# A change to a kernel

A Trainium2 kernel in raw Bass. Each change is traced through the code before it is run; then its result is given, and at the end why.

## The inputs

The reference program's inputs, by name, type and shape:

~~~text
x: float32 [6144, 128]
adj: int32 [6144, 6144]
L0_gnn_input: float32 [6144, 128]
L0_gnn_weight: float32 [128, 128]
L1_gnn_attn: float32 [256, 1]
L2_gnn_W: float32 [128, 128]
L2_gnn_a: float32 [256, 1]
L3_gnn_Ws: float32 [128, 128]
L3_gnn_a: float32 [256, 1]
~~~

## The kernel

This version passes the check below. Parts that the changes do not touch are left out, as marked.

~~~python
import concourse.bass as bass
from concourse import mybir
# ... lines 3 to 9 stand in the diff
T = N // P
BANK = 512
CH = N // BANK
TPC = BANK // P
LAYERS = 4
SLOPE = 0.2
EPS = 1e-5
PENALTY = [-1e30, -1e9, -9e15, -9e15]
SCALE = [1.0 / 0.07, 1.0, 1.0, 1.0]
def general_path(nc, r, adj_d, x_d, inp_d, out_d):
    X, H, HT, VAL, COL, ADJ, PEN = r.region
    E, QT, PT = HT, H, PEN
# ... lines 22 to 27 left out
    def sp(eng):
        eng.dma_start(x3(X), row_major(x_d)).then_inc(g["x_loaded"], 16)
        eng.dma_start(x3(VAL), row_major(inp_d)).then_inc(g["x_loaded"], 16)
        for L in range(LAYERS):
            with eng.Fori(0, T) as t:
                eng.wait_ge(g["penalty_ready"], t + (L * T + 1))
                eng.dma_start(ADJ[:, :].rearrange("p (o j) -> p o j", o=1).bitcast(I32),
                              adj_v[:, bass.ds(t, 1), :]).then_inc(g["adj_loaded"], 16)
        eng.wait_ge(g["row_done"], LAYERS * T)
        eng.dma_start(row_major(out_d), x3(X)).then_inc(g["stored"], 16)
        eng.wait_ge(g["stored"], 16)
    def vector(eng):
        n = [0]
        def link(ins):
            n[0] += 1
            ins.then_inc(g["vector_step"], 1)
            eng.wait_ge(g["vector_step"], n[0])
        nc.vector.memset(r.scrap[:], 0.0).then_inc(g["penalty_ready"], 1)
        eng.wait_ge(g["x_loaded"], 32)
        evac = 0
        for L in range(LAYERS):
# ... lines 49 to 55 left out
            nc.vector.reduce_sum(r.var[:], x3(PEN), AX.X).then_inc(g["var_ready"], 1)
            eng.wait_ge(g["std_ready"], L + 1)
            link(nc.vector.reciprocal(r.rstd[:], r.std[:]))
            nc.vector.scalar_tensor_tensor(out=h, in0=h, scalar=0.0, in1=r.rstd[:].unsqueeze(2).to_broadcast((P, T, D)),
                                           op0=ALU.max, op1=ALU.mult).then_inc(g["h_ready"], 1)
            for c in range(CH):
                eng.wait_ge(g["psum_filled"], evac + 1)
                nc.vector.tensor_copy(HT[:, c * BANK:(c + 1) * BANK], r.ps[c % 4][:, :]).then_inc(g["psum_emptied"], 1)
                evac += 1
            if L == 0:
                for dst in (QT, COL):
                    for c in range(CH):
                        eng.wait_ge(g["psum_filled"], evac + 1)
                        nc.vector.tensor_copy(dst[:, c * BANK:(c + 1) * BANK], r.ps[c % 4][:, :]).then_inc(g["psum_emptied"], 1)
                        evac += 1
            else:
                for t in range(T):
# ... lines 73 to 75 left out
                    nc.vector.tensor_copy(r.score[:, t, :], r.ps[t % 4][:, D:D + 2]).then_inc(g["psum_emptied"], 1)
                    evac += 1
                for c in range(CH):
                    eng.wait_ge(g["psum_filled"], evac + 1)
                    nc.vector.tensor_copy(COL[:, c * BANK:(c + 1) * BANK], r.ps[c % 4][:, :]).then_inc(g["psum_emptied"], 1)
# ... lines 81 to 86 left out
            with eng.Fori(0, T) as t:
                k = [0]
                def step(ins):
                    k[0] += 1
                    ins.then_inc(g["vector_step"], 1)
                    eng.wait_ge(g["vector_step"], t * per + (base + k[0]))
                eng.wait_ge(g["adj_loaded"], t * 16 + 16 * (L * T + 1))
                nc.vector.tensor_scalar(PEN[:, :], ADJ[:, :].bitcast(I32), 0.0, PENALTY[L], ALU.is_le, ALU.mult).then_inc(g["penalty_ready"], 1)
# ... lines 95 to 105 left out
                nc.vector.tensor_scalar(E[:, :], E[:, :], r.rowmax[:, 0:1], SCALE[L], ALU.subtract, ALU.mult).then_inc(g["masked"], 1)
# ... lines 107 to 110 left out
                nc.vector.tensor_tensor(xt, xt, r.agg[:].rearrange("p (o d) -> p o d", o=1), ALU.add).then_inc(g["row_done"], 1)
                assert k[0] == per
            n[0] = base + T * per
    def scalar(eng):
        eng.wait_ge(r.eps_ready, 1)
        for L in range(LAYERS):
            eng.wait_ge(g["var_ready"], L + 1)
            nc.scalar.activation(r.std[:], r.var[:], ACT.Sqrt, bias=r.eps[:, 0:1], scale=1.0 / D).then_inc(g["std_ready"], 1)
            with eng.Fori(0, T) as t:
                if L == 0:
                    for c in range(CH):
                        eng.wait_ge(g["score_filled"], t * CH + (c + 1))
                        nc.scalar.copy(E[:, c * BANK:(c + 1) * BANK], r.ps[c % 4][:, :]).then_inc(g["scores_ready"], 1)
                eng.wait_ge(g["masked"], t + (L * T + 1))
                nc.scalar.activation(E[:, :], E[:, :], ACT.Exp, accum_out=r.z[:, 0:1]).then_inc(g["probs_ready"], 1)
                for c in range(CH):
                    eng.wait_ge(g["probs_turned"], t * CH + (L * T * CH + c + 1))
                    nc.scalar.copy(PT[:, c * BANK:(c + 1) * BANK], r.ps[c % 4][:, :]).then_inc(g["turned_copied"], 1)
    def tensor(eng):
# ... lines 130 to 134 left out
        for L in range(LAYERS):
            eng.wait_ge(g["h_ready"], L + 1)
            if L:
                eng.wait_ge(g["turned_copied"], L * T * CH)
            for c in range(CH):
                fill(filled + 1)
                for q in range(TPC):
                    t = c * TPC + q
                    last = nc.tensor.transpose(r.ps[c % 4][:, q * P:(q + 1) * P], x3(H)[:, t, :], r.ident[:])
                last.then_inc(g["psum_filled"], 1)
                filled += 1
            eng.wait_ge(g["psum_emptied"], filled)
            if L == 0:
                for c in range(CH):
                    fill(filled + 1)
                    nc.tensor.matmul(r.ps[c % 4][:, :], r.w0[:], HT[:, c * BANK:(c + 1) * BANK], start=True, stop=True).then_inc(g["psum_filled"], 1)
                    filled += 1
                for c in range(CH):
                    fill(filled + 1)
                    for q in range(TPC):
                        last = nc.tensor.transpose(r.ps[c % 4][:, q * P:(q + 1) * P], x3(VAL)[:, c * TPC + q, :], r.ident[:])
                    last.then_inc(g["psum_filled"], 1)
                    filled += 1
            else:
                for t in range(T):
                    fill(filled + 1)
                    lo = D if L == 1 else 0
                    nc.tensor.matmul(r.ps[t % 4][:, lo:D + 2], HT[:, t * P:(t + 1) * P], r.wext[L][:, lo:D + 2], start=True, stop=True).then_inc(g["psum_filled"], 1)
                    filled += 1
                for c in range(CH):
                    fill(filled + 1)
                    nc.tensor.matmul(r.ps[c % 4][:, :], r.target_rep[L][:], HT[:, c * BANK:(c + 1) * BANK], start=True, stop=True).then_inc(g["psum_filled"], 1)
                    filled += 1
            eng.wait_ge(g["psum_emptied"], filled)
            with eng.Fori(0, T) as t:
                if L == 0:
                    eng.wait_ge(g["query_ready"], t + 1)
                    for c in range(CH):
                        if c >= 4:
                            eng.wait_ge(g["scores_ready"], t * CH + (c - 3))
                        nc.tensor.matmul(r.ps[c % 4][:, :], r.query[:], COL[:, c * BANK:(c + 1) * BANK], start=True, stop=True).then_inc(g["score_filled"], 1)
                eng.wait_ge(g["probs_ready"], t + (L * T + 1))
                for c in range(CH):
                    if c >= 4:
                        eng.wait_ge(g["turned_copied"], t * CH + (L * T * CH + c - 3))
                    for q in range(TPC):
                        b = c * TPC + q
                        last = nc.tensor.transpose(r.ps[c % 4][:, q * P:(q + 1) * P], E[:, b * P:(b + 1) * P], r.ident[:])
                    last.then_inc(g["probs_turned"], 1)
                eng.wait_ge(g["turned_copied"], t * CH + (L * T * CH + CH))
                for b in range(T):
                    last = nc.tensor.matmul(r.ps[4][:, 0:D], PT[:, b * P:(b + 1) * P], values(L)[:, b, :], start=(b == 0), stop=(b == T - 1))
                last.then_inc(g["aggregated"], 1)
    return sp, vector, scalar, tensor
SEG = 3
# ... lines 190 to 196 stand in the diff
REC = 144
# ... lines 198 to 204 stand in the diff
GROUP = 3
def chunk_tiles(c):
    t0, n, k = CHUNKS[c]
    return [t for t in range(t0, t0 + n) if t < SLOT_TILES[0]]
# ... lines 209 to 218 stand in the diff
    at = [0]
    def take(start, size):
        assert start + size <= 7 * N, (start, size)
        return A[:, start:start + size]
    adjb = [take(i * N, N).bitcast(I32) for i in range(3)]
    mask_w = SEG * (SW + FOUND) // 2
    mask = [take(3 * N + i * mask_w, mask_w).bitcast(BF16).rearrange("p (s w) -> p s w", s=SEG) for i in range(2)]
    o = 3 * N + 2 * mask_w
    rec = take(o, T * REC).rearrange("p (t c) -> p t c", t=T)
    o_inp = o + T * REC
    inp = take(o_inp, T * ROW0).rearrange("p (t c) -> p t c", t=T)
# ... lines 230 to 239 stand in the diff
    o += 2 * GROUP * D
    htb = [take(o + i * GROUP * D, GROUP * D) for i in range(2)]
    o += 2 * GROUP * D
    assert o <= o_inp
    o = o_inp + T * ROW0
    prod = take(o, CAP * D)
    ZW = ZT * P
    s_row, m_row = take(o, ZW), take(o + ZW, ZW)
    db = [take(o + (2 + i) * ZW, ZW) for i in range(3)]
# ... lines 249 to 255 stand in the diff
        eng.dma_start(rec[:, :, 0:D], row_major(x_d)).then_inc(f["x_loaded"], 16)
        eng.dma_start(inp[:, :, 0:D], row_major(inp_d)).then_inc(f["inp_loaded"], 16)
        with eng.Fori(0, T // 3 - 1) as i:
            for b in range(3):
                eng.wait_ge(f["mask_made"], i * (3 * SEG) + (b + 1) * SEG)
                eng.dma_start(adjb[b].rearrange("p (o j) -> p o j", o=1),
                              adj_v[:, bass.ds(i * 3 + (b + 3), 1), :]).then_inc(f["adj_loaded%d" % b], 16)
        eng.wait_ge(f["place_ready"], 1)
        eng.dma_start(row_major(tab_d[0]), inp).then_inc(f["table0_written"], 16)
# ... lines 265 to 272 stand in the diff
        eng.memset(r.tri[:], 1.0).then_inc(f["pool_step"], 1)
        eng.wait_ge(f["pool_step"], 1)
        eng.affine_select(out=r.tri[:], in_=r.tri[:], compare_op=ALU.is_gt, fill=0.0, base=0,
                          pattern=[[1, P]], channel_multiplier=-1).then_inc(f["tri_ready"], 1)
        eng.wait_ge(f["place_ready"], 1)
        for t in range(T):
            nc.gpsimd.indirect_dma_start(out=rec_d[:, :], out_offset=bass.IndirectOffsetOnAxis(ap=r.place[:, t:t + 1], axis=0),
                                         in_=rec[:, t, :], in_offset=None).then_inc(f["rec_scattered"], 16)
        for L in range(LAYERS):
            if L == 0:
# ... lines 283 to 294 stand in the diff
                    for s in range(k):
                        w = (i * k + s) * width
# ... lines 297 to 312 stand in the diff
    def vector(eng):
        n = [0]
        def link(ins):
            n[0] += 1
            ins.then_inc(f["vector_step"], 1)
            eng.wait_ge(f["vector_step"], n[0])
        V = nc.vector
# ... lines 320 to 325 stand in the diff
        for b in range(2):
            V.memset(mask[b][:, :, SW:], 1.0).then_inc(f["mask_free"], 1)
        with eng.Fori(0, T // 2) as i:
            for b in range(2):
                eng.wait_ge(f["mask_made"], i * (2 * SEG) + (b + 1) * SEG)
                V.memset(r.scrap[:], 0.0)
                eng.sem_clear(f["search_step"])
                k = [0]
                def step(ins, w=1):
                    k[0] += w
                    ins.then_inc(f["search_step"], w)
                    eng.wait_ge(f["search_step"], k[0])
                for s in range(SEG):
                    last = V.max_index(r.found[:, s * FOUND:(s + 1) * FOUND], r.ones_needle[:], mask[b][:, s, :])
                step(last)
                V.tensor_tensor(r.number[:], r.found[:], r.seg_base[:], ALU.add).then_inc(f["mask_free"], 1)
                eng.wait_ge(f["mask_free"], i * 2 + (b + 3))
# ... lines 343 to 347 left out
        eng.wait_ge(f["mask_made"], T * SEG)
        eng.wait_ge(f["id_ready"], 1)
# ... lines 350 to 353 left out
        for i in range(CLASSES):
            deg = CLASSES - 1 - i
            last = V.tensor_scalar(r.ind[:, i, :], r.deg[:], float(deg), None, ALU.is_ge if i == 0 else ALU.is_equal)
# ... lines 357 to 362 left out
        V.memset(r.scrap[:], 0.0).then_inc(f["classes_ready"], 1)
        eng.wait_ge(f["ranks_ready"], 1)
# ... lines 365 to 367 left out
        link(V.tensor_tensor_scan(out=r.cum[:], data0=r.onesrow[:], data1=r.tot[:], initial=0.0, op0=ALU.mult, op1=ALU.add))
# ... lines 369 to 373 left out
        V.tensor_copy(r.flag[:], r.bad2[:, 1:2]).then_inc(f["flag_ready"], 1)
# ... lines 375 to 382 left out
        link(V.tensor_copy(r.highf[:], r.high[:]))
        eng.wait_ge(f["inp_loaded"], 16)
        eng.wait_ge(f["x_loaded"], 16)
        link(V.scalar_tensor_tensor(out=inp[:, :, D], in0=r.lowf[:], scalar=float(T), in1=r.highf[:], op0=ALU.mult, op1=ALU.add))
        V.tensor_copy(r.place[:], inp[:, :, D]).then_inc(f["place_ready"], 1)
        eng.wait_ge(f["rec_loaded"], 16)
        nb = recp[:, :, REC_NB:REC_NB + SLOTS]
# ... lines 390 to 395 stand in the diff
            t0, m, k = CHUNKS[c]
            for t in range(t0, t0 + m):
                last = V.bn_stats(r.bn[:, t, :], xp[:, t, :])
            link(last)
# ... lines 400 to 422 stand in the diff
                pr = prod[:, 0:m * k * D].rearrange("p (t k d) -> p t k d", t=m, k=k)
                link(V.tensor_tensor(pr, rows[:, :, :, 0:D], q, ALU.mult))
                V.tensor_copy(r.index[:, t0:t0 + m, 0:k], rows[:, :, :, D]).then_inc(f["places_ready"], 1)
                link(V.reduce_sum(e, pr, AX.X))
            else:
                link(V.tensor_tensor(e, rows[:, :, :, D + 1], vals[L][:, t0:t0 + m, D].unsqueeze(2).to_broadcast((P, m, k)), ALU.add))
                link(V.scalar_tensor_tensor(out=e, in0=e, scalar=SLOPE, in1=e, op0=ALU.mult, op1=ALU.max))
            link(V.tensor_tensor(e, e, r.pen[:, t0:t0 + m, 0:k], ALU.add))
# ... lines 431 to 445 stand in the diff
                link(V.tensor_tensor(r.mx[:, 0:m], r.mx[:, 0:m], r.has[:, t0:t0 + m], ALU.mult))
            link(V.tensor_tensor(e, e, r.mx[:, 0:m].unsqueeze(2).to_broadcast((P, m, k)), ALU.mult))
            for s in range(k):
                for i in range(m):
                    last = V.scalar_tensor_tensor(out=xp[:, t0 + i, :], in0=rows[:, i, s, 0:D], scalar=ef[:, i * k + s:i * k + s + 1],
# ... lines 451 to 501 stand in the diff
                finish_norm(L + 1, NC - 1)
    def scalar(eng):
        S = nc.scalar
        eng.wait_ge(f["mask_free"], 2)
        with eng.Fori(0, T // 6) as i:
            for u in range(6):
                eng.wait_ge(f["adj_loaded%d" % (u % 3)], i * 32 + (16 * (u // 3) + 16))
                eng.wait_ge(f["mask_free"], i * 6 + (u + 1))
# ... lines 510 to 525 stand in the diff
                        h = vals[1][:, t, 0:D] if s == 1 else hb[G % 2][:, q, :]
# ... lines 527 to 540 stand in the diff
                    hi = ROW if s else D
                    src = r.ps[2 + G % 2][:, 0:len(ts) * ROW].rearrange("p (t w) -> p t w", w=ROW)[:, :, lo:hi]
                    dst = (vals[s] if s else q_or_v)[:, ts[0]:ts[0] + len(ts), lo:hi]
                    if s == 1 and ts[0] >= ZERO_T:
                        q = (ts[0] - ZERO_T) * P
                        S.copy(s_row[:, q:q + len(ts) * P], r.ps[5][:, 0:len(ts) * P])
                    S.copy(dst, src).then_inc(f["projected_copied"], 1)
        def mean(n, L):
            eng.wait_ge(f["mean_summed"], n)
            if n > 1:
                eng.wait_ge(f["chunk_done"], L * NC)
# ... lines 552 to 558 stand in the diff
                std(0, c + 1)
            project(0, c)
        for L in range(LAYERS):
            if L != 1:
# ... lines 563 to 580 stand in the diff
                        dense_exp(DENSE[c][-1])
            if L < LAYERS - 1:
                project(L + 1, NC - 1)
    def tensor(eng):
        M = nc.tensor
        eng.wait_ge(f["tri_ready"], 1)
        eng.wait_ge(f["classes_ready"], 1)
        CT = CLASSES * T
        ind = r.ind[:, :, :].rearrange("p c t -> p (c t)")
# ... lines 590 to 600 stand in the diff
                    for q, t in enumerate(groups[i]):
                        h = vals[1][:, t, 0:D] if s == 1 else hb[G % 2][:, q, :]
# ... lines 603 to 609 stand in the diff
                        eng.wait_ge(f["projected_copied"], G - 1)
                    if s == 1 and ts[0] >= ZERO_T:
                        if ts[0] > ZERO_T:
                            eng.wait_ge(f["projected_copied"], G)
                        M.matmul(r.ps[5][:, 0:len(ts) * P], r.source_rep[:], htb[G % 2][:, 0:len(ts) * P], start=True, stop=True)
                    for q, t in enumerate(ts):
                        lhs = htb[G % 2][:, q * P:(q + 1) * P]
                        o = q * ROW
                        if s == 0:
                            last = M.matmul(r.ps[2 + G % 2][:, o:o + D], lhs, r.w0[:], start=True, stop=True)
                        else:
                            lo = D if s == 1 else 0
                            last = M.matmul(r.ps[2 + G % 2][:, o + lo:o + ROW], lhs, r.wext[s][:, lo:ROW], start=True, stop=True)
                    last.then_inc(f["projected"], 1)
# ... lines 624 to 626 left out
        for L in range(LAYERS):
            if L != 1:
                if L == 0:
                    eng.wait_ge(f["inp_loaded"], 16)
                else:
                    eng.wait_ge(f["projected_copied"], (L + 1) * NG)
                v = inp if L == 0 else vals[L]
                if L == 2:
                    eng.wait_ge(f["chunk_done"], 2 * NC)
# ... lines 636 to 641 stand in the diff
                if L == 1:
                    for j in DENSE[c]:
# ... lines 644 to 659 stand in the diff
class Names:
    pass
def semaphores(nc, ctx, prefix, names):
    return {name: ctx.enter_context(nc.semaphore(prefix + name)) for name in names.split()}
def setup(nc, r, w0_d, attn_d, w2_d, a2_d, w3_d, a3_d):
    def sp(eng):
        eng.dma_start(r.w0[:], w0_d).then_inc(r.weights_loaded, 16)
        for k in range(2):
            eng.dma_start(r.wext[1][:, D + k:D + k + 1], attn_d[k * D:(k + 1) * D, :]).then_inc(r.weights_loaded, 16)
        for L, w, a in ((2, w2_d, a2_d), (3, w3_d, a3_d)):
            eng.dma_start(r.wext[L][:, 0:D], w).then_inc(r.weights_loaded, 16)
            eng.dma_start(r.arow[L][:], a.rearrange("n o -> (o n)").partition_broadcast(P)).then_inc(r.weights_loaded, 16)
    def gpsimd(eng):
        eng.memset(r.ident[:], 0.0).then_inc(r.ident_ready, 1)
        eng.wait_ge(r.ident_ready, 1)
        eng.affine_select(out=r.ident[:], in_=r.ident[:], compare_op=ALU.not_equal, fill=1.0, base=0,
                          pattern=[[-1, P]], channel_multiplier=1).then_inc(r.weights_ready, 1)
    def vector(eng):
# ... lines 678 to 680 left out
        for L in (2, 3):
            for k in range(2):
                nc.vector.tensor_tensor(r.wa[:], r.wext[L][:, 0:D], r.arow[L][:, k * D:(k + 1) * D], ALU.mult).then_inc(r.setup_step, 1)
                n += 1
                eng.wait_ge(r.setup_step, n)
                nc.vector.reduce_sum(r.wext[L][:, D + k:D + k + 1], r.wa[:], AX.X).then_inc(r.setup_step, 1)
                n += 1
                eng.wait_ge(r.setup_step, n)
        for L in (1, 2, 3):
            last = nc.vector.tensor_copy(r.target_rep[L][:], r.wext[L][:, D + 1:D + 2].to_broadcast((P, P)))
            last.then_inc(r.weights_ready, 1)
        nc.vector.tensor_copy(r.source_rep[:], r.wext[1][:, D:D + 1].to_broadcast((P, P))).then_inc(r.weights_ready, 1)
# ... lines 693 to 696 left out
def gnn_kernel(nc, x, adj, inp, w0, attn, w2, a2, w3, a3, out):
    ctx = ExitStack()
    with ctx:
        def sb(name, shape, dt=F32):
            return ctx.enter_context(nc.sbuf_tensor(name, shape, dt))
        def dram(name, shape):
            return nc.dram_tensor(name, shape, F32, kind="Internal").ap()
# ... lines 704 to 710 stand in the diff
        r.w0 = sb("w0", [P, D])
        r.wext = [None] + [sb(f"wext{L}", [P, D + 2]) for L in (1, 2, 3)]
        r.arow = [None, None] + [sb(f"arow{L}", [P, 2 * D]) for L in (2, 3)]
        r.target_rep = [None] + [sb(f"target_rep{L}", [P, P]) for L in (1, 2, 3)]
        r.wa, r.ident, r.query, r.agg = (sb(n, [P, P]) for n in ("wa", "ident", "query", "agg"))
        r.eps, r.scrap, r.rowmax, r.negmax, r.z, r.rz = (sb(n, [P, 1]) for n in ("eps", "scrap", "rowmax", "negmax", "z", "rz"))
# ... lines 717 to 723 stand in the diff
        r.seg_base, r.number, r.number2 = (sb(n, [P, SEG * FOUND]) for n in ("seg_base", "number", "number2"))
        r.found = sb("found", [P, SEG * FOUND], U32)
        r.best = sb("best", [P, 2 * FOUND])
        r.cnt = sb("cnt", [P, T, SEG])
        r.deg, r.posf, r.lowf, r.highf, r.has, r.empty, r.shift = (sb(n, [P, T]) for n in ("deg", "posf", "lowf", "highf", "has", "empty", "shift"))
        r.own_id, r.posi, r.low, r.high, r.place, r.own_p = (sb(n, [P, T], I32) for n in ("own_id", "posi", "low", "high", "place", "own_p"))
        r.ind = sb("ind", [P, CLASSES, T])
        r.tot, r.cum, r.onesrow = (sb(n, [P, CLASSES * T]) for n in ("tot", "cum", "onesrow"))
        r.caps, r.over = (sb(n, [P, CLASSES]) for n in ("caps", "over"))
        r.flag = sb("flag", [P, 1], I32)
        r.index0, r.index = (sb(n, [P, T, SLOTS], I32) for n in ("index0", "index"))
        r.pen = sb("pen", [P, T, SLOTS])
        r.bn = sb("bn", [P, T, 6])
        r.mv = sb("mv", [P, T, 2])
# ... lines 738 to 751 stand in the diff
                               "psum_filled psum_emptied query_ready score_filled scores_ready masked probs_ready probs_turned turned_copied aggregated")
        setup_sp, setup_pool, setup_dve = setup(nc, r, w0, attn, w2, a2, w3, a3)
        g_sp, g_dve, g_act, g_pe = general_path(nc, r, adj, x, inp, out)
        f_sp, f_pool, f_dve, f_act, f_pe = fast_path(nc, r, adj, x, inp, out, rec_d, tab_d)
        block = ctx.enter_context(nc.Block())
        def otherwise(eng, program):
            eng.wait_ge(r.fast["stored"], 16 * T)
# ... lines 759 to 800 left out
~~~

## The check

Each version is built for the chip and then run in the instruction-level simulator with its race detector on. The run must end, and the outputs must be finite and agree with the reference within bounds. A version can fail by a data race, a semaphore race, a deadlock, NaN or inf, wrong values, a read of memory that it has not written, or a refusal by the build. The simulator fills memory that was never written with NaN and refuses most reads of bytes that still belong to an earlier tile.

## Change 1, to the kernel above

~~~diff
--- before.py
+++ after.py
@@ -3,7 +3,6 @@
 from contextlib import ExitStack
 F32, I32, U32, BF16 = mybir.dt.float32, mybir.dt.int32, mybir.dt.uint32, mybir.dt.bfloat16
 ALU, ACT, AX = mybir.AluOpType, mybir.ActivationFunctionType, mybir.AxisListType
-RMAX = bass.bass_isa.ReduceOp.max
 P = 128
 N = 6144
 D = 128
@@ -190,7 +189,7 @@
 SW = N // SEG
 FOUND = 8
 SLOTS = 12
-SLOT_TILES = [44, 31, 18, 9, 4, 2] + [1] * (SLOTS - 6)
+SLOT_TILES = [43, 30, 17, 8, 4, 2] + [1] * (SLOTS - 6)
 ZERO_T = 40
 ZT = T - ZERO_T
 CLASSES = 8
@@ -198,7 +197,7 @@
 REC_NB, REC_ID = D, D + SLOTS
 ROW = D + 2
 ROW0 = D + 1
-CHUNKS = [(0, 1, 12), (1, 1, 6), (2, 2, 5), (4, 5, 4), (9, 5, 3), (14, 4, 3), (18, 7, 2), (25, 6, 2), (31, 9, 1), (40, 8, 1)]
+CHUNKS = [(0, 1, 12), (1, 1, 6), (2, 2, 5), (4, 4, 4), (8, 5, 3), (13, 4, 3), (17, 7, 2), (24, 6, 2), (30, 10, 1), (40, 4, 1), (44, 4, 0)]
 NC = len(CHUNKS)
 RING = 3
 CAP = 20
@@ -209,10 +208,14 @@
 def chunk_groups(c):
     t0, n, k = CHUNKS[c]
     return [list(range(t, min(t + GROUP, t0 + n))) for t in range(t0, t0 + n, GROUP)]
-FIRST_GROUP = [sum(len(chunk_groups(i)) for i in range(c)) for c in range(NC + 1)]
-NG = FIRST_GROUP[NC]
+ORDER = [[0, 1, 2, 3, 10, 4, 5, 6, 7, 8, 9], list(range(NC))] + 2 * [[0, 1, 2, 3, 10, 4, 5, 6, 7, 8, 9]]
+NG = sum(len(chunk_groups(c)) for c in range(NC))
 GATHERS = [len(chunk_tiles(c)) * CHUNKS[c][2] for c in range(NC)]
-DENSE = [list(range(c * T // (NC - 1), (c + 1) * T // (NC - 1))) for c in range(NC - 1)] + [[]]
+def stage_order(s):
+    return ORDER[max(s - 1, 0)]
+def groups_before(s, n):
+    return sum(len(chunk_groups(c)) for c in stage_order(s)[:n])
+DENSE = [list(range(n * T // (NC - 2), (n + 1) * T // (NC - 2))) for n in range(NC - 2)] + [[], []]
 def fast_path(nc, r, adj_d, x_d, inp_d, out_d, rec_d, tab_d):
     f = r.fast
     A = r.arena
@@ -230,10 +233,11 @@
     recp = take(0, T * REC).rearrange("p (t c) -> p t c", t=T)
     xp = recp[:, :, 0:D]
     o = T * REC
-    q_or_v = take(o, T * ROW).rearrange("p (t c) -> p t c", t=T)
-    o += T * ROW
-    v_odd = take(o, T * ROW).rearrange("p (t c) -> p t c", t=T)
-    o += T * ROW
+    q_or_v1 = take(o, T * (ROW + 1)).rearrange("p (t c) -> p t c", t=T)
+    o += T * (ROW + 1)
+    v_odd1 = take(o, T * (ROW + 1)).rearrange("p (t c) -> p t c", t=T)
+    o += T * (ROW + 1)
+    q_or_v, v_odd = q_or_v1[:, :, 1:], v_odd1[:, :, 1:]
     gat = [take(o + i * CAP * ROW, CAP * ROW) for i in range(RING)]
     o += RING * CAP * ROW
     hb = [take(o + i * GROUP * D, GROUP * D).rearrange("p (t c) -> p t c", t=GROUP) for i in range(2)]
@@ -249,7 +253,10 @@
     vals = [None, v_odd, q_or_v, v_odd]
     row_major = lambda d: d.rearrange("(p t) d -> p t d", t=T)
     adj_v = adj_d.rearrange("(p t) j -> p t j", t=T)
-    DEN = list(range(T))
+    DB = 3
+    def dense_out(t):
+        q = t - ZERO_T
+        return r.ps[4 + q // 3][:, q % 3 * (D + 1):(q % 3 + 1) * (D + 1)]
     def sp(eng):
         for t in range(3):
             eng.dma_start(adjb[t].rearrange("p (o j) -> p o j", o=1), adj_v[:, t:t + 1, :]).then_inc(f["adj_loaded%d" % t], 16)
@@ -265,8 +272,9 @@
         eng.wait_ge(f["rec_scattered"], 16 * T)
         eng.dma_start(recp, rec_d.rearrange("(p t) c -> p t c", t=T)).then_inc(f["rec_loaded"], 16)
         for s in (1, 2, 3):
-            for c, (t0, n, k) in enumerate(CHUNKS):
-                eng.wait_ge(f["projected_copied"], s * NG + FIRST_GROUP[c + 1])
+            for i, c in enumerate(stage_order(s)):
+                t0, n, k = CHUNKS[c]
+                eng.wait_ge(f["projected_copied"], s * NG + groups_before(s, i + 1))
                 eng.dma_start(row_major(tab_d[s])[:, t0:t0 + n, :], vals[s][:, t0:t0 + n, :]).then_inc(f["table_written"], 16)
     def gpsimd(eng):
         nc.gpsimd.iota(r.own_id[:], pattern=[[1, T]], base=0, channel_multiplier=T).then_inc(f["id_ready"], 1)
@@ -283,12 +291,13 @@
                 eng.wait_ge(f["index_ready"], 1)
                 eng.wait_ge(f["table0_written"], 16)
             else:
-                eng.wait_ge(f["places_ready"], NC)
+                eng.wait_ge(f["places_ready"], NC - 1)
                 eng.wait_ge(f["table_written"], 16 * NC * L)
             width = ROW if L else ROW0
             index = r.index if L else r.index0
-            for c, (t0, n, k) in enumerate(CHUNKS):
-                g = L * NC + c
+            for n, c in enumerate(ORDER[L]):
+                k = CHUNKS[c][2]
+                g = L * NC + n
                 if g >= RING:
                     eng.wait_ge(f["chunk_done"], g - RING + 1)
                 for i, t in enumerate(chunk_tiles(c)):
@@ -297,16 +306,14 @@
                         nc.gpsimd.indirect_dma_start(out=gat[g % RING][:, w:w + width], out_offset=None, in_=tab_d[L][:, :],
                                                      in_offset=bass.IndirectOffsetOnAxis(ap=index[:, t, s:s + 1], axis=0)
                                                      ).then_inc(f["gathered%d" % (g % RING)], 16)
-                if L == 1 and c == 0:
-                    eng.wait_ge(f["target_max"], 1)
-                    nc.gpsimd.partition_all_reduce(r.dmax_all[:], r.dmax[:], P, r.RMAX).then_inc(f["target_max_all"], 1)
-                if L == LAYERS - 1 and c >= 2:
-                    store(eng, c - 2)
-        for c in (NC - 2, NC - 1):
-            store(eng, c)
+                if L == LAYERS - 1 and n >= 2:
+                    store(eng, n - 2)
+        for n in (NC - 2, NC - 1):
+            store(eng, n)
         eng.wait_ge(f["stored"], 16 * T)
-    def store(eng, c):
-        eng.wait_ge(f["chunk_done"], (LAYERS - 1) * NC + c + 1)
+    def store(eng, n):
+        eng.wait_ge(f["chunk_done"], (LAYERS - 1) * NC + n + 1)
+        c = ORDER[LAYERS - 1][n]
         for t in range(CHUNKS[c][0], CHUNKS[c][0] + CHUNKS[c][1]):
             nc.gpsimd.indirect_dma_start(out=out_d[:, :], out_offset=bass.IndirectOffsetOnAxis(ap=r.own_p[:, t:t + 1], axis=0),
                                          in_=xp[:, t, :], in_offset=None).then_inc(f["stored"], 16)
@@ -320,6 +327,7 @@
         V.memset(r.minus_half[:], -0.5)
         V.memset(r.ones_needle[:], 1.0)
         V.memset(r.ones[:], 1.0)
+        V.memset(r.zeros[:], 0.0)
         for s in range(SEG):
             last = V.memset(r.seg_base[:, s * FOUND:(s + 1) * FOUND], float(s * SW + 1))
         link(last)
@@ -390,6 +398,7 @@
         V.tensor_scalar(r.index0[:], nb, -1.0, 0.0, ALU.add, ALU.max).then_inc(f["index_ready"], 1)
         link(V.tensor_copy(r.own_p[:], recp[:, :, REC_ID]))
         link(V.tensor_scalar(r.pen[:], nb, 0.0, -1e30, ALU.is_le, ALU.mult))
+        V.memset(v_odd1[:, :, 0:1], 1.0)
         V.tensor_scalar(r.has[:], recp[:, :, REC_NB], 0.0, None, ALU.is_gt)
         link(V.tensor_scalar(r.empty[:], recp[:, :, REC_NB], 0.0, None, ALU.is_le))
         def stats(c):
@@ -400,23 +409,26 @@
             for t in range(t0, t0 + m):
                 last = V.bn_aggr(r.mv[:, t, :], r.bn[:, t, :])
             last.then_inc(f["stats_ready"], 1)
-        def finish_norm(s, c):
-            t0, m, k = CHUNKS[c]
-            eng.wait_ge(f["std_ready"], s * NC + c + 1)
+        def finish_norm(s, n_):
+            t0, m, k = CHUNKS[stage_order(s)[n_]]
+            eng.wait_ge(f["std_ready"], s * NC + n_ + 1)
             link(V.reciprocal(r.rstd[:, t0:t0 + m], r.std[:, t0:t0 + m]))
             V.scalar_tensor_tensor(out=r.shift[:, t0:t0 + m], in0=r.mv[:, t0:t0 + m, 0], scalar=-1.0, in1=r.rstd[:, t0:t0 + m],
                                    op0=ALU.mult, op1=ALU.mult).then_inc(f["norm_ready"], 1)
         arrived = [0] * RING
-        def chunk_scores(L, c):
+        def chunk_scores(L, at_):
+            c = ORDER[L][at_]
             t0, m, k = CHUNKS[c]
             m = len(chunk_tiles(c))
-            g = L * NC + c
+            g = L * NC + at_
+            if not k:
+                return
             arrived[g % RING] += 16 * GATHERS[c]
             w = ROW if L else ROW0
             rows = gat[g % RING][:, 0:m * k * w].rearrange("p (t k w) -> p t k w", t=m, k=k)
             e = r.e[g % 2][:, 0:m * k].rearrange("p (t k) -> p t k", k=k)
             if L == 0:
-                eng.wait_ge(f["projected_copied"], FIRST_GROUP[c + 1])
+                eng.wait_ge(f["projected_copied"], groups_before(0, at_ + 1))
             eng.wait_ge(f["gathered%d" % (g % RING)], arrived[g % RING])
             if L == 0:
                 q = q_or_v[:, t0:t0 + m, 0:D].unsqueeze(2).to_broadcast((P, m, k, D))
@@ -431,15 +443,24 @@
             mx = r.mx[:, 0:m]
             link(V.reduce_max(mx, e, AX.X))
             V.tensor_tensor(e, e, mx.unsqueeze(2).to_broadcast((P, m, k)), ALU.subtract).then_inc(f["scores_ready"], 1)
-        def chunk_sum(L, c):
+        def chunk_sum(L, at_):
+            c = ORDER[L][at_]
+            t0, m, k = CHUNKS[c]
+            if k:
+                neighbour_sum(L, c, L * NC + at_)
+            if L == 1 and c == NC - 1:
+                no_neighbours(L, range(ZERO_T, T))
+            if L != 1 and c >= NC - 2:
+                no_neighbours(L, range(t0, t0 + m))
+        def neighbour_sum(L, c, g):
             t0, m, k = CHUNKS[c]
             m = len(chunk_tiles(c))
-            g = L * NC + c
             w = ROW if L else ROW0
             rows = gat[g % RING][:, 0:m * k * w].rearrange("p (t k w) -> p t k w", t=m, k=k)
             ef = r.e[g % 2]
             e = ef[:, 0:m * k].rearrange("p (t k) -> p t k", k=k)
-            eng.wait_ge(f["exp_ready"], g + 1)
+            scored[0] += 1
+            eng.wait_ge(f["exp_ready"], scored[0])
             link(V.reduce_sum(r.mx[:, 0:m], e, AX.X))
             link(V.reciprocal(r.mx[:, 0:m], r.mx[:, 0:m]))
             if t0 + m > ZERO_T:
@@ -451,51 +472,51 @@
                                                   in1=xp[:, t0 + i, :], op0=ALU.mult, op1=ALU.add)
                 if s < k - 1:
                     link(last)
-            if c < NC - 1:
-                link(last)
-                return
             link(last)
+        def no_neighbours(L, tiles):
             if L == 1:
                 eng.wait_ge(f["dense_used"], T)
-                link(V.reciprocal(m_row[:, 0:BANK], r.ps[6][:, :]))
-                link(V.reciprocal(m_row[:, BANK:ZW], r.ps[7][:, :]))
-                link(V.tensor_tensor(s_row[:, 0:BANK], r.ps[4][:, :], m_row[:, 0:BANK], ALU.mult))
-                V.tensor_tensor(s_row[:, BANK:ZW], r.ps[5][:, :], m_row[:, BANK:ZW], ALU.mult).then_inc(f["dense_scaled"], 1)
-                eng.wait_ge(f["dense_turned"], 1)
+                for t in tiles:
+                    link(V.reciprocal(r.zr[:, t - ZERO_T:t - ZERO_T + 1], dense_out(t)[:, 0:1]))
+                link(V.tensor_tensor(r.zr[:], r.zr[:], r.empty[:, ZERO_T:T], ALU.mult))
             else:
                 eng.wait_ge(f["mean_ready"], 1 + (L + 1) // 2)
-            for t in range(ZERO_T, T):
-                q = (t - ZERO_T) * P
-                row = r.ps[6 + q // BANK][:, q % BANK:q % BANK + P] if L == 1 else r.meanrow[:]
-                last = V.scalar_tensor_tensor(out=xp[:, t, :], in0=row, scalar=r.empty[:, t:t + 1], in1=xp[:, t, :], op0=ALU.mult, op1=ALU.add)
+            for t in tiles:
+                row, w = (dense_out(t)[:, 1:D + 1], r.zr[:, t - ZERO_T:t - ZERO_T + 1]) if L == 1 else (r.meanrow[:], r.empty[:, t:t + 1])
+                last = V.scalar_tensor_tensor(out=xp[:, t, :], in0=row, scalar=w, in1=xp[:, t, :], op0=ALU.mult, op1=ALU.add)
             link(last)
-        for c in range(NC):
-            stats(c)
-            if c:
-                finish_norm(0, c - 1)
+        scored = [0]
+        for n_ in range(NC):
+            stats(stage_order(0)[n_])
+            if n_:
+                finish_norm(0, n_ - 1)
         finish_norm(0, NC - 1)
         for L in range(LAYERS):
             if L == 1:
                 eng.wait_ge(f["projected_copied"], 2 * NG)
                 link(V.reduce_max(r.dmax[:], vals[1][:, :, D + 1], AX.X))
                 V.memset(r.scrap[:], 0.0).then_inc(f["target_max"], 1)
+                eng.wait_ge(f["target_max_turned"], 1)
+                link(V.reduce_max(r.dmax_one[:], r.ps[7][0:1, 0:P], AX.X))
+                V.memset(r.scrap[:], 0.0).then_inc(f["target_max"], 1)
+                eng.wait_ge(f["target_max_turned"], 2)
+                link(V.tensor_copy(r.dmax_all[:], r.ps[7][:, P:P + 1]))
             for c in range(NC):
-                chunk_scores(L, c)
                 if L == 1 and c == 0:
-                    eng.wait_ge(f["target_max_all"], 1)
                     link(V.tensor_scalar(m_row, s_row, r.dmax_all[:, 0:1], None, ALU.add))
                     link(V.scalar_tensor_tensor(out=m_row, in0=m_row, scalar=SLOPE, in1=m_row, op0=ALU.mult, op1=ALU.max))
                     link(V.tensor_scalar(m_row, m_row, PENALTY[1], None, ALU.add))
+                chunk_scores(L, c)
                 if c and L < LAYERS - 1:
                     finish_norm(L + 1, c - 1)
                 chunk_sum(L, c)
                 V.memset(r.scrap[:], 0.0).then_inc(f["chunk_done"], 1)
                 if L < LAYERS - 1:
-                    stats(c)
+                    stats(ORDER[L][c])
                 if L == 1:
                     for j in DENSE[c]:
                         eng.wait_ge(f["dense_added"], j + 1)
-                        b = db[j % 3]
+                        b = db[j % DB]
                         link(V.scalar_tensor_tensor(out=b, in0=b, scalar=SLOPE, in1=b, op0=ALU.mult, op1=ALU.max))
                         V.scalar_tensor_tensor(out=b, in0=b, scalar=PENALTY[1], in1=m_row, op0=ALU.add, op1=ALU.subtract).then_inc(f["dense_shifted"], 1)
             if L < LAYERS - 1:
@@ -510,16 +531,16 @@
                 for s in range(SEG):
                     S.activation(mask[u % 2][:, s, 0:SW], adjb[u % 3][:, s * SW:(s + 1) * SW], ACT.Sign, bias=r.minus_half[:, 0:1],
                                  accum_out=r.cnt[:, bass.ds(i * 6 + u, 1), s]).then_inc(f["mask_made"], 1)
-        def std(s, c):
-            t0, m, k = CHUNKS[c]
-            eng.wait_ge(f["stats_ready"], s * NC + c + 1)
+        def std(s, n):
+            t0, m, k = CHUNKS[stage_order(s)[n]]
+            eng.wait_ge(f["stats_ready"], s * NC + n + 1)
             S.activation(r.std[:, t0:t0 + m], r.mv[:, t0:t0 + m, 1], ACT.Sqrt, bias=r.eps[:, 0:1]).then_inc(f["std_ready"], 1)
-        def project(s, c):
-            groups = chunk_groups(c)
-            eng.wait_ge(f["norm_ready"], s * NC + c + 1)
+        def project(s, n):
+            groups = chunk_groups(stage_order(s)[n])
+            eng.wait_ge(f["norm_ready"], s * NC + n + 1)
             for i in range(len(groups) + 2):
                 if i < len(groups):
-                    G = s * NG + FIRST_GROUP[c] + i
+                    G = s * NG + groups_before(s, n) + i
                     if G >= 2:
                         eng.wait_ge(f["turned"], G - 1)
                     for q, t in enumerate(groups[i]):
@@ -527,14 +548,14 @@
                         last = S.activation(h, xp[:, t, :], ACT.Relu, bias=r.shift[:, t:t + 1], scale=r.rstd[:, t:t + 1])
                     last.then_inc(f["h_ready"], 1)
                 if 0 <= i - 1 < len(groups):
-                    G = s * NG + FIRST_GROUP[c] + i - 1
+                    G = s * NG + groups_before(s, n) + i - 1
                     w = len(groups[i - 1]) * D
                     eng.wait_ge(f["turned"], G + 1)
                     if G >= 2:
                         eng.wait_ge(f["projected"], G - 1)
                     S.copy(htb[G % 2][:, 0:w], r.ps[G % 2][:, 0:w]).then_inc(f["turned_copied"], 1)
                 if 0 <= i - 2 < len(groups):
-                    G = s * NG + FIRST_GROUP[c] + i - 2
+                    G = s * NG + groups_before(s, n) + i - 2
                     ts = groups[i - 2]
                     eng.wait_ge(f["projected"], G + 1)
                     lo = D if s == 1 else 0
@@ -552,7 +573,8 @@
             S.mul(r.meanrow[:], r.ps[4][:, 0:D], 1.0 / N).then_inc(f["mean_ready"], 1)
         def dense_exp(j):
             eng.wait_ge(f["dense_shifted"], j + 1)
-            S.activation(db[j % 3], db[j % 3], ACT.Exp).then_inc(f["dense_exp"], 1)
+            S.activation(db[j % DB], db[j % DB], ACT.Exp).then_inc(f["dense_exp"], 1)
+        scored = 0
         std(0, 0)
         for c in range(NC):
             if c + 1 < NC:
@@ -563,18 +585,20 @@
                 mean(1 + (L + 1) // 2, L)
             for c in range(NC):
                 g = L * NC + c
-                m = len(chunk_tiles(c)) * CHUNKS[c][2]
-                eng.wait_ge(f["scores_ready"], g + 1)
-                S.activation(r.e[g % 2][:, 0:m], r.e[g % 2][:, 0:m], ACT.Exp, scale=SCALE[L]).then_inc(f["exp_ready"], 1)
+                m = GATHERS[ORDER[L][c]]
+                if m:
+                    scored += 1
+                    eng.wait_ge(f["scores_ready"], scored)
+                    S.activation(r.e[g % 2][:, 0:m], r.e[g % 2][:, 0:m], ACT.Exp, scale=SCALE[L]).then_inc(f["exp_ready"], 1)
                 if L < LAYERS - 1:
                     if c:
                         project(L + 1, c - 1)
                     std(L + 1, c)
                 if L == 1:
                     for j in DENSE[c]:
-                        if j >= 3:
-                            eng.wait_ge(f["dense_used"], j - 2)
-                        S.activation(db[j % 3], s_row, ACT.Identity, bias=vals[1][:, j, D + 1:D + 2]).then_inc(f["dense_added"], 1)
+                        if j >= DB:
+                            eng.wait_ge(f["dense_used"], j - DB + 1)
+                        S.activation(db[j % DB], s_row, ACT.Identity, bias=vals[1][:, j, D + 1:D + 2]).then_inc(f["dense_added"], 1)
                         if j > DENSE[c][0]:
                             dense_exp(j - 1)
                     if DENSE[c]:
@@ -590,11 +614,11 @@
         M.matmul(r.ps[1][:, 0:CT], r.ones[:], ind, start=True, stop=True)
         M.matmul(r.ps[0][:, 0:CT], r.tri[:], ind, start=True, stop=True)
         M.matmul(r.ps[0][:, CT:CT + 1], r.ones[:], r.bad[:], start=True, stop=True).then_inc(f["ranks_ready"], 1)
-        def project(s, c):
-            groups = chunk_groups(c)
+        def project(s, n):
+            groups = chunk_groups(stage_order(s)[n])
             for i in range(len(groups) + 1):
                 if i < len(groups):
-                    G = s * NG + FIRST_GROUP[c] + i
+                    G = s * NG + groups_before(s, n) + i
                     eng.wait_ge(f["h_ready"], G + 1)
                     if G >= 2:
                         eng.wait_ge(f["turned_copied"], G - 1)
@@ -603,7 +627,7 @@
                         last = M.transpose(r.ps[G % 2][:, q * P:(q + 1) * P], h, r.ident[:])
                     last.then_inc(f["turned"], 1)
                 if i >= 1:
-                    G = s * NG + FIRST_GROUP[c] + i - 1
+                    G = s * NG + groups_before(s, n) + i - 1
                     ts = groups[i - 1]
                     eng.wait_ge(f["turned_copied"], G + 1)
                     if G >= 2:
@@ -636,6 +660,11 @@
                 for t in range(T):
                     last = M.matmul(r.ps[4][:, 0:D], r.ones[:], v[:, t, 0:D], start=(t == 0), stop=(t == T - 1))
                 last.then_inc(f["mean_summed"], 1)
+            if L == 1:
+                eng.wait_ge(f["target_max"], 1)
+                M.transpose(r.ps[7][0:1, 0:P], r.dmax[:], r.ident[:]).then_inc(f["target_max_turned"], 1)
+                eng.wait_ge(f["target_max"], 2)
+                M.matmul(r.ps[7][:, P:P + 1], r.ones[0:1, :], r.dmax_one[:], start=True, stop=True).then_inc(f["target_max_turned"], 1)
             for c in range(NC):
                 if L < LAYERS - 1 and c:
                     project(L + 1, c - 1)
@@ -644,16 +673,12 @@
                         eng.wait_ge(f["dense_exp"], j + 1)
                         if j == 0:
                             eng.wait_ge(f["mean_ready"], 1)
-                        for half in range(ZW // BANK):
-                            w = db[j % 3][:, half * BANK:(half + 1) * BANK]
-                            M.matmul(r.ps[4 + half][:, :], vals[1][:, j, 0:D], w, start=(j == 0), stop=(j == T - 1))
-                            last = M.matmul(r.ps[6 + half][:, :], r.ones[:], w, start=(j == 0), stop=(j == T - 1))
+                            for b in range(4, 7):
+                                M.matmul(r.ps[b][:, :], r.zeros[:], db[0][:, 0:BANK], start=True, stop=False, skip_group_check=True)
+                        for t in range(ZERO_T, T):
+                            q = (t - ZERO_T) * P
+                            last = M.matmul(dense_out(t), db[j % DB][:, q:q + P], v_odd1[:, j, 0:D + 1], start=False, stop=(j == T - 1), skip_group_check=True)
                         last.then_inc(f["dense_used"], 1)
-            if L == 1:
-                eng.wait_ge(f["dense_scaled"], 1)
-                for t in range(ZT):
-                    last = M.transpose(r.ps[6 + t * P // BANK][:, t * P % BANK:t * P % BANK + P], s_row[:, t * P:(t + 1) * P], r.ident[:])
-                last.then_inc(f["dense_turned"], 1)
             if L < LAYERS - 1:
                 project(L + 1, NC - 1)
     return sp, gpsimd, vector, scalar, tensor
@@ -704,7 +729,6 @@
         r = Names()
         r.weights_loaded, r.weights_ready, r.ident_ready, r.eps_ready, r.setup_step = (
             ctx.enter_context(nc.semaphore(n)) for n in ("weights_loaded", "weights_ready", "ident_ready", "eps_ready", "setup_step"))
-        r.RMAX = RMAX
         r.arena = sb("arena", [P, 7 * N])
         r.region = [r.arena[:, i * N:(i + 1) * N] for i in range(7)]
         r.ps = [ctx.enter_context(nc.psum_tensor(f"ps{i}", [P, BANK], F32)) for i in range(8)]
@@ -717,7 +741,8 @@
         r.mean, r.var, r.std, r.rstd = (sb(n, [P, T]) for n in ("mean", "var", "std", "rstd"))
         r.score = sb("score", [P, T, 2])
         r.WEIGHTS_READY = 5
-        r.tri, r.ones, r.source_rep = (sb(n, [P, P]) for n in ("tri", "ones", "source_rep"))
+        r.tri, r.ones, r.zeros, r.source_rep = (sb(n, [P, P]) for n in ("tri", "ones", "zeros", "source_rep"))
+        r.zr, r.dmax_one = sb("zr", [P, ZT]), sb("dmax_one", [1, 1])
         r.minus_half, r.dmax, r.dmax_all, r.bad = (sb(n, [P, 1]) for n in ("minus_half", "dmax", "dmax_all", "bad"))
         r.bad2 = sb("bad2", [P, 2])
         r.ones_needle = sb("ones_needle", [P, FOUND], BF16)
@@ -738,14 +763,14 @@
         r.e = [sb(f"e{i}", [P, CAP]) for i in range(2)]
         r.mx = sb("mx", [P, 16])
         r.meanrow = r.agg
-        names = ("adj_loaded0 adj_loaded1 adj_loaded2 chunk_done classes_ready dense_exp dense_added "
-                 "dense_scaled dense_shifted dense_turned dense_used exp_ready flag_ready gathered0 "
-                 "gathered1 gathered2 h_ready id_ready index_ready inp_loaded mask_free "
-                 "mask_made mean_ready mean_summed norm_ready place_ready places_ready pool_step "
-                 "projected projected_copied ranks_ready rec_loaded rec_scattered scores_ready search_step "
-                 "stats_ready std_ready stored table0_written table_written target_max target_max_all "
-                 "tri_ready turned turned_copied vector_step x_loaded ").split()
-        r.fast = semaphores(nc, ctx, "f_", " ".join(names))
+        names = ("adj_loaded0 adj_loaded1 adj_loaded2 chunk_done classes_ready dense_added dense_exp "
+                 "dense_shifted dense_used exp_ready flag_ready gathered0 gathered1 gathered2 "
+                 "h_ready id_ready index_ready inp_loaded mask_free mask_made mean_ready "
+                 "mean_summed norm_ready place_ready places_ready pool_step projected projected_copied "
+                 "ranks_ready rec_loaded rec_scattered scores_ready search_step stats_ready std_ready "
+                 "stored table0_written table_written target_max target_max_turned tri_ready turned "
+                 "turned_copied vector_step x_loaded ")
+        r.fast = semaphores(nc, ctx, "f_", names)
         rec_d = dram("records", (N, REC))
         tab_d = [dram(f"table{L}", (N, ROW if L else ROW0)) for L in range(LAYERS)]
         r.general = semaphores(nc, ctx, "g_", "x_loaded adj_loaded penalty_ready row_done stored vector_step var_ready std_ready h_ready "
~~~

### Trace

1. The diff, hunk by hunk.
 - RMAX is removed, with `partition_all_reduce` and `r.RMAX`.
 - SLOT_TILES and CHUNKS change; there are now 11 chunks, the last being (44, 4, 0).
 - FIRST_GROUP becomes ORDER, `stage_order` and `groups_before`; DENSE is re-split.
 - `q_or_v1` and `v_odd1` gain a leading column; arena offsets shift.
 - `dense_out(t)` puts [P, 129] slices in ps[4] to ps[6].
 - sp, gpsimd and store walk ORDER; `places_ready` is awaited at NC - 1.
 - Vector: `r.zeros`, the ones column, position indices, `neighbour_sum` and `no_neighbours`, a target-max exchange through ps[7], `scored`.
 - Scalar: position indices, `scored`, DB.
 - Tensor: two small ps[7] operations, a zeroing matmul, per-tile dense matmuls; the dense_scaled and dense_turned block goes.
 - New SBUF: `zeros`, `zr`, `dmax_one`; the semaphore list changes.

2. Counts. CHUNKS cover 1+1+2+4+5+4+7+6+10+4+4 = 48 tiles, so every tile is covered once. Slot demand is 12, 6, 10, 16, 15, 12, 14, 12, 10, 3, 0, with chunk 9 limited to tiles 40 to 42 by SLOT_TILES[0] = 43. The largest is 16, under CAP = 20. `places_ready` is raised once for each chunk with k > 0, ten times, which equals NC - 1. DENSE has nine non-empty entries ending at 48, then two empty ones, so indexing with c up to 10 is legal.

3. Arena. T*(ROW+1) = 48*131 = 6288 words. `q_or_v1` is 6912 to 13200 and `v_odd1` 13200 to 19488; the ring of 3*20*130 = 7800 ends at 27288, hb at 28056 and htb at 28824. `o_inp` = 18432 + 6168 + 6912 = 31512, so `assert o <= o_inp` holds. The second part starts at o = 31512 + 48*129 = 37704. The printed lines are `prod = take(o, CAP * D)` and then `s_row, m_row = take(o, ZW), take(o + ZW, ZW)`, with no advance of o between them. Thus prod is 37704 to 40264 and s_row is 37704 to 38728: they share bytes. The db buffers end at 37704 + 5120 = 42824, under 43008, so space is fine. Does anything keep prod and s_row apart in time? That is taken up in step 6.

4. Target max. The transpose of `r.dmax` [128, 1] writes ps[7][0:1, 0:128] after `target_max` reaches 1. Vector waits `target_max_turned` 1, reduces into `dmax_one`, raises `target_max` to 2; the K = 1 matmul with `r.ones[0:1, :]` spreads it to column P. Vector then waits for 2 and copies. TensorE and VectorE alternate on the bank, each behind a semaphore. No cycle appears, since the vector's preceding wait, `projected_copied` 2*NG, is met by projections finishing before the tensor queue reaches this block.

5. Dense accumulation. With q from 0 to 7, `dense_out` uses banks 4, 5, 6 at columns 0, 129, 258, ending at 387 of 512. The zeroing matmuls carry `start=True` over whole banks; the later ones carry `start=False`. The Trainium skill says a start matmul clears the written bits of the bank and sets those of the columns it writes, so the later ones add onto 0. `db[0]` was written and exponentiated before the `dense_exp` wait for j = 0, hence zero times finite values. The ones column comes from `V.memset(v_odd1[:, :, 0:1], 1.0)` after rec_loaded; later vals[1] writes skip it because v_odd starts at column 1.

6. Reordering against the shared bytes. `stage_order(1)` is ORDER[0] = [0, 1, 2, 3, 10, 4, 5, ...]. Stage 1 is projected during layer 0, so position 4 is chunk 10, tiles 44 to 47, groups [44, 45, 46] and [47]. In scalar `project(1, 4)` the condition `s == 1 and ts[0] >= ZERO_T` holds for both groups. `S.copy(s_row[:, q:q + len(ts) * P], ...)` then writes s_row columns 512 to 896 and 896 to 1024. In the earlier version the only tiles from 40 on were in the last chunk, so that copy came after all of layer 0's scores.

7. When can that copy run? Scalar reaches `project(1, 4)` in iteration c = 5 of L = 0, after the Exp, and waits `norm_ready` 1*11 + 4 + 1 = 16. Vector at iteration 5 does `chunk_scores(0, 5)` for chunk 4, writing prod 0 to 16*128 = 2048 and reducing it under link, then `finish_norm(1, 4)`, which gives that 16. Up to here prod's earlier uses precede the copy.

8. What does vector do next? `chunk_sum(0, 5)` waits `exp_ready` 5 (positions 0 to 3 and 5), which scalar raised before entering `project(1, 4)`. Then come chunk_done, `stats(4)` and `chunk_scores(0, 6)`, chunk 5: m = 5, k = 3, so `link(V.tensor_tensor(pr, ...))` writes prod columns 0 to 1920, covering 512 to 1024. Is there a wait tying it to the s_row copy? Its waits are `projected_copied` at `groups_before(0, 7)`, a stage 0 count already passed, and the gather semaphore. The gathers for g = 6 wait `chunk_done` 4, raised by vector. `finish_norm(1, 5)`, whose std follows `project(1, 4)` on scalar, comes only after these scores. So nothing orders the ScalarE copy and the VectorE product: two engines write the same SBUF bytes, and `reduce_sum` reads them. The Trainium skill says engines run independently except through semaphores.

9. Is it only a possible overlap? The missing edge is structural, present on every schedule. Even if the copy always won or lost the race at position 6, position 7 (chunk 6, 4*3*128 = 1536 columns) would write over s_row again, so layer 1's source scores for tiles 44 to 47 would also be wrong later.

10. Other waits near the finding: chunk 10 at layer 0 returns from scores, adds the mean behind `mean_ready` 1, and raises chunk_done. Scalar skips its Exp, and `scored` matches on both sides, so no hang precedes the finding. Dense scheduling in layer 1 comes after it.

11. Weighing: the unordered s_row and prod writes in layer 0 are met first, on every schedule; the overwritten s_row values follow behind. The build has no visible reason to refuse, and no deadlock is met before. The expected result is a data race between ScalarE's s_row copy and VectorE's product in the shared arena bytes.

Verdict before the run: it fails with a data race (chance of passing: 4 in 100).

### Result

The version failed with a data race.

~~~text
RaceCondition: Single-core race (core 0)
WRITE(arena) without proper synchronization with prior op WRITE(arena) which is Activation instruction #283, but this WRITE is only synchronized with Activation instructions through #276.
Prior Instruction I-5708 : ACT TensorCopy wait:S[f_projected]>=28 out=[dt.float32@arena_set+38216:[[43008, 128], [1, 384]]] in=[dt.float32@ps5_set:[[512, 128], [1, 384]]] 
Current Instruction I-2528 : DVE TensorTensor wait:S[f_gathered0]>=640 out=[dt.float32@arena_set+37704:[[43008, 128], [1, 1536]]] in=[dt.float32@arena_set+19488:[[43008, 128], [129, 12], [1, 128]], dt.float32@arena_set+8616:[[43008, 128], [131, 4], [0, 3], [1, 128]]] op=AluOpType.mult  update:S[f_vector_step]++1
~~~

## Trying a fix

Step 8 found it: I-5708 is the `s_row` copy at 37704 + 512; I-2528 is the product into `prod`, 1536 wide for chunk 5 (m = 4), not 1920. A repair separates them. The chunk split also put layer 1's `stats(9)` before `no_neighbours` updates tiles 40 to 43.

~~~diff
--- before.py
+++ after.py
@@ -249,6 +249,6 @@
     prod = take(o, CAP * D)
     ZW = ZT * P
-    s_row, m_row = take(o, ZW), take(o + ZW, ZW)
-    db = [take(o + (2 + i) * ZW, ZW) for i in range(3)]
+    s_row, m_row = take(o + 4 * ZW, ZW), take(o, ZW)
+    db = [take(o + (1 + i) * ZW, ZW) for i in range(3)]
     vals = [None, v_odd, q_or_v, v_odd]
     row_major = lambda d: d.rearrange("(p t) d -> p t d", t=T)
@@ -449,5 +449,5 @@
             if k:
                 neighbour_sum(L, c, L * NC + at_)
-            if L == 1 and c == NC - 1:
+            if L == 1 and c == NC - 2:
                 no_neighbours(L, range(ZERO_T, T))
             if L != 1 and c >= NC - 2:
~~~

`s_row` now occupies 41800 to 42824, past the end of `prod` at 40264 and inside 43008; `m_row` and `db` reuse `prod` only in layer 1, behind `scores_ready`. Moving `no_neighbours` to position 9 puts it before `stats(9)` and the scalar reads of those tiles. `DENSE` ends at position 8, so `dense_used` can reach T without a cycle. The risk left is a hidden fault in the new dense accumulation or the ps[7] exchange. Chance of passing: 82 in 100.

The patched version passed the check.

The run confirms that the two edits together pass; it does not show them singly, and the patched version was not run on a chip. Moving `s_row` cures the reported race. The `no_neighbours` move has no run of its own; by the code it is needed for tiles 40 to 43. With it, vector awaits `dense_used` T one position earlier, before `stats(9)`. One phrase of the try is inexact: only `db`, which ScalarE writes first, stands behind `scores_ready`. VectorE writes `m_row` itself, before layer 1's first scores, and the `link` waits on its layer 0 products and sums keep it apart from `prod`.

## Why change 1 failed

Buffers that share arena bytes need an order between their conflicting uses, here made by semaphores. The passing kernel had this overlap too, but there the only chunk with tiles from `ZERO_T` on came last and was projected after layer 0's loop, when every product was done; `ORDER` took that protection away. A chip would be harmed: engines are ordered only by semaphores (the Trainium skill, the architecture overview), and position 7's product overwrites `s_row` anyway.

The trace in hindsight. The forecast was right, and by the right cause: steps 3, 6 and 8 decided it. Step 7's "16*128 = 2048" is false: chunk 4 has 5*3 = 15 rows, 1920. Step 8's "m = 5, k = 3" and "columns 0 to 1920" are false: chunk 5 has m = 4, k = 3, 1536. Step 9's "chunk 6, 4*3*128 = 1536" is false: 7*2*128 = 1792. Each still covers columns 512 to 1024, so the conclusions stand. Step 9's overwrite is certain by the code but was not run separately; the patched version lacks it, since `prod` and `s_row` no longer share bytes. The trace does not mention that layer 1's `stats(9)` came before `no_neighbours` on tiles 40 to 43.

To carry over. When a change reorders which chunk is processed when, look for arena buffers that share bytes and check that each pair's uses are still separated by a semaphore under the new order. When it splits a chunk, check that each tile's last update still comes before its statistics.
